# A change to a kernel

A Trainium2 kernel in raw Bass. Each change is traced through the code before it is run; then its result is given, and at the end why.

## The inputs

From the reference program:

~~~python
kernel_name = 'mk_macaron_d2_jaxref_r4_6ea76e'
~~~

The reference program's inputs, by name, type and shape:

~~~text
L0_attn_x: float32 [8, 1024, 256]
L0_attn_w_qkv: float32 [256, 768]
L0_attn_w_out: float32 [256, 256]
L0_attn_b_out: float32 [256]
L0_ffn_Wr: float32 [256, 8]
L0_ffn_br: float32 [8]
L0_ffn_W_up: float32 [4, 256, 682]
L0_ffn_b_up: float32 [4, 682]
L0_ffn_W_down: float32 [8, 682, 256]
L0_ffn_b_down: float32 [8, 256]
L1_attn_ln_gamma: float32 [256]
L1_attn_ln_beta: float32 [256]
L1_attn_in_proj_w: float32 [1024, 256]
L1_attn_conv_w: float32 [512, 1, 4]
L1_attn_conv_b: float32 [512]
L1_attn_x_proj_w: float32 [96, 512]
L1_attn_dt_proj_w: float32 [512, 64]
L1_attn_dt_proj_b: float32 [512]
L1_attn_A_log: float32 [512, 16]
L1_attn_D: float32 [512]
L1_attn_out_proj_w: float32 [256, 512]
L1_ffn_W_r: float32 [256, 256]
L1_ffn_W_k: float32 [256, 256]
L1_ffn_W_v: float32 [256, 256]
L1_ffn_mu_r: float32 [256]
L1_ffn_mu_k: float32 [256]
~~~

## The kernel

This version passes the check below. Parts that the changes do not touch are left out, as marked.

~~~python
import concourse.bass as bass
from concourse import mybir
from contextlib import ExitStack
fp32 = mybir.dt.float32
bf16 = mybir.dt.bfloat16
fp16 = mybir.dt.float16
i32 = mybir.dt.int32
ACT = mybir.ActivationFunctionType
ALU = mybir.AluOpType
AX = mybir.AxisListType
P = 128
B, L, D = 8, 1024, 256
N_TOK = B * L
LT = L // P
DH = D // P
TILES = N_TOK // P
BANK = 512
# ... lines 18 to 30 left out
        self.eng, self.sem, self.base, self.n = eng, sem, 0, 0
# ... lines 32 to 42 left out
class Pool_:
# ... lines 44 to 50 left out
    def sb(self, name, shape, dt=fp32):
        return self.ctx.enter_context(self.nc.sbuf_tensor(f"{self.stage}_{name}", shape, dt))
    def ps(self, name, shape, dt=fp32):
        return self.ctx.enter_context(self.nc.psum_tensor(f"{self.stage}_{name}", shape, dt))
    def sem(self, name):
        self.all_sems.append(self.nc.alloc_semaphore(f"{self.stage}_{name}"))
        return self.all_sems[-1]
    def sems(self, name, n=2):
        return [self.sem(f"{name}{u}") for u in range(n)]
# ... lines 60 to 66 left out
        ins = dve.bn_aggr(mv[:, t, :], stats[:, t, :])
# ... lines 68 to 73 left out
        ins = dve.tensor_scalar(xn[:, t, :], x[:, t, :], mv[:, t, 0:1], rstd[:, t:t + 1],
                                ALU.subtract, ALU.mult)
# ... lines 76 to 84 left out
def moe(nc, tag, x_in, x_out, xn_dram, Wr, br, Wup, bup, Wdown, bdown, consts, front=None):
# ... lines 86 to 98 left out
def moe_router(nc, tag, x_in, x_out, xn_dram, Wr, br, consts, logit, fixed, front):
    with ExitStack() as ctx:
        a = Pool_(nc, ctx, tag)
        QC = 32
        NX, NO, NN, NPS = 5, 4, 3, 8
        ident = a.sb("ident", [P, P])
# ... lines 105 to 139 left out
        with nc.Block() as block:
# ... lines 141 to 286 left out
            def _(dve):
                def summed(b):
                    dve.wait_ge(xb_ready, b + 1)
                    for k in range(4):
                        dve.wait_ge(o_ready, 4 * b + k + 1)
                        y = xt[b % NX][:, 2 * k:2 * k + 2, :].rearrange("p t d -> p (t d)")
                        dve.tensor_tensor(y, y, bank(b, "o", k)[:, :], ALU.add).then_inc(y_ready, 1)
# ... lines 294 to 530 left out
def moe_ffn(nc, tag, x_out, xn_dram, wup, bu, bu_hi, Wdown, bdown, ident, slots):
# ... lines 532 to 534 left out
    with ExitStack() as ctx:
# ... lines 536 to 560 left out
        with nc.Block() as block:
# ... lines 562 to 572 left out
            def _(pool):
# ... lines 574 to 583 left out
                def add(n):
# ... lines 585 to 628 left out
            def _(dve):
# ... lines 630 to 635 left out
                def scale(n):
# ... lines 637 to 708 left out
NH, HD = 16, 16
# ... lines 710 to 730 left out
def qkv(nc, tag, x_in, qs, ks, vs, Wqkv, consts, group0):
    with ExitStack() as ctx:
        a = Pool_(nc, ctx, tag)
        ident = a.sb("ident", [P, P])
# ... lines 735 to 940 left out
def attention(nc, tag, qs, ks, vs, oT, rdd, consts, group0, next_in, next_tiles):
    with ExitStack() as ctx:
# ... lines 943 to 977 left out
        NU = len(UNITS)
        DIAGS = [n for n, (kt, q0, _) in enumerate(UNITS) if q0 == kt * P]
        FIRSTS, LASTS = (0, 4), (3, NU - 1)
# ... lines 981 to 985 left out
        LAG = 2
# ... lines 987 to 1008 left out
        upto, done, k, work = [], 0, 0, 0
# ... lines 1010 to 1024 left out
        with nc.Block() as block:
# ... lines 1026 to 1130 left out
            def _(act):
# ... lines 1132 to 1136 left out
                for k in range(GROUPS * NU):
# ... lines 1138 to 1141 left out
                    for i, (x, c) in enumerate(SHARES[n]):
                        s = slots_to(k) + i
                        act.wait_ge(e_ready, s + 1)
                        act.activation(wt[k % NW][:, x:x + c, 0:q1 - q0],
                                       psE[s % NE][:, 0:c * (q1 - q0)].rearrange("p (x q) -> p x q", x=c), ACT.Exp,
                                       scale=HD ** -0.5).then_inc(w_ready, 1)
# ... lines 1148 to 1202 left out
            def _(pe):
# ... lines 1204 to 1260 left out
                for k in range(GROUPS * NU):
# ... lines 1262 to 1264 left out
                    early = (k - LAG) % NU not in FIRSTS
# ... lines 1266 to 1276 left out
def channel_mix(nc, tag, x_in, x_out, WrT, WkT, WvT, mu, consts):
    with ExitStack() as ctx:
        a = Pool_(nc, ctx, tag)
        ident = a.sb("ident", [P, P])
# ... lines 1281 to 1284 left out
        NX, NPS = 5, 8
# ... lines 1286 to 1292 left out
        before = a.sb("before", [P, 2, DH, L])
# ... lines 1294 to 1316 left out
        with nc.Block() as block:
# ... lines 1318 to 1354 left out
            def _(act):
# ... lines 1356 to 1367 left out
                def shifted(b, k):
# ... lines 1369 to 1373 left out
                    act.activation(before[:, m, h, :], xT[b % 2][:, h, 0:L], ACT.Copy,
                                   scale=omu[:, m, h:h + 1]).then_inc(before_ready, 1)
# ... lines 1376 to 1411 left out
            def _(dve):
# ... lines 1413 to 1425 left out
                def normed(b, t):
# ... lines 1427 to 1431 left out
                    dve.tensor_scalar(xn[b % 2][:, t, :], xt[b % NX][:, t, :], mv[b % 2][:, t, 0:1],
                                      rstd[b % 2][:, t:t + 1], ALU.subtract, ALU.mult).then_inc(xn_ready, 1)
                def mixed(b):
                    if b >= 2:
                        dve.wait_ge(r_ready, 4 * (b - 1))
                    for k in range(4):
                        m, h = 1 - k // 2, k % 2
                        dve.wait_ge(before_ready, 4 * b + k + 1)
                        dve.scalar_tensor_tensor(mix[b % 2][:, m, h, :], xT[b % 2][:, h, 1:1 + L], mus[:, m, h:h + 1],
                                                 before[:, m, h, :], ALU.mult, ALU.add).then_inc(mix_ready, 1)
# ... lines 1442 to 1444 left out
                dve.tensor_scalar(omu[:, :, :], mus[:, :, :], -1.0, 1.0, ALU.mult, ALU.add).then_inc(omu_ready, 1)
# ... lines 1446 to 1456 left out
                for b in range(B):
# ... lines 1458 to 1462 left out
                    for c in range(4):
# ... lines 1464 to 1467 left out
                        dve.scalar_tensor_tensor(y[:, c, :], bank(b, "v", c)[:, :], 0.5, sg[:, c, :],
                                                 ALU.mult, ALU.mult).then_inc(y_ready, 1)
# ... lines 1470 to 1473 left out
            def _(pe):
# ... lines 1475 to 1497 left out
                for i, (b, kind, k) in enumerate(USES):
# ... lines 1499 to 1503 left out
                    elif kind == "k":
# ... lines 1505 to 1507 left out
                    elif kind == "r":
# ... lines 1509 to 1515 left out
DI, NS, TAPS, DTR = 512, 16, 4, 64
IT_ = DI // P
XR = DTR + 2 * NS
EPS2 = 1e-6
DG = 32
NB = P // DG
NQ = NS // NB
# ... lines 1523 to 1525 left out
def due(n, c):
    if n < TWICE:
        return T_B + 2 + (n * LT + c) * 40 // (TWICE * LT)
    if n < 2 * NB:
        return 56 + c // 4
# ... lines 1531 to 1537 stand in the diff
        slot = early["diag"][:, :, :, :].rearrange("p n c q -> p n (c q)")
        def over(n, parts):
            return slot[:, n:n + parts, :]
        w_in = dlt0[:, 0:2, :].rearrange("p r t -> p (r t)").rearrange("p (h e) -> p h e", h=DH)
# ... lines 1542 to 1550 left out
        NX, NCV, NPS, NDU = 3, 3, 4, 3
# ... lines 1552 to 1556 left out
        mv = [a.sb(f"mv{u}", [P, LT, 2]) for u in range(2)]
        veps, veps2 = a.sb("veps", [P, LT]), a.sb("veps2", [P, LT])
        r1 = a.sb("r1", [P, LT])
        r12, one_r, mr = ([a.sb(f"{n}{u}", [P, LT]) for u in range(2)] for n in ("r12", "one_r", "mr"))
        hT = [over(12 + 2 * u, 2) for u in range(2)]
        cv = [dlt0[:, 2, :], dlt0[:, 3, :], duT0[:, :, :].rearrange("p c d -> p (c d)")]
        zs = [slot[:, 20 + j, :] for j in range(3)] + [a.sb("zs3", [P, L])]
        uc = [over(16, IT_), a.sb("uc1", [P, IT_, L])]
        xd = a.sb("xd", [P, L])
        dl = [[ct[:, j, :] for j in range(IT_)], [a.sb(f"dl1_{j}", [P, L]) for j in range(IT_)]]
        pos = [a.sb(f"pos{j}", [P, L]) for j in range(IT_)]
        du = [a.sb(f"du{u}", [P, L]) for u in range(NDU)]
        ps = [a.ps(f"ps{k}", [P, L]) for k in range(NPS)]
        consts_loaded, fills_ready = a.sem("consts_loaded"), a.sem("fills_ready")
        x_loaded, xr_stored = a.sems("x_loaded", NX), a.sem("xr_stored")
        bn_ready, stats_ready, p_step, scales_ready = (a.sem(n) for n in ("bn_ready", "stats_ready", "p_step", "scales_ready"))
        r12_ready, r1_ready = a.sem("r12_ready"), a.sem("r1_ready")
        xm_ready, xr_ready = a.sem("xm_ready"), a.sem("xr_ready")
        t_ready, hT_ready = a.sem("t_ready"), a.sem("hT_ready")
        u_ready, z_ready, xp_ready, dt_ready = (a.sem(n) for n in ("u_ready", "z_ready", "xp_ready", "dt_ready"))
        c0_ready, c_step, cv_ready, uc_ready = (a.sem(n) for n in ("c0_ready", "c_step", "cv_ready", "uc_ready"))
        zs_ready, xd_ready = a.sem("zs_ready"), a.sem("xd_ready")
# ... lines 1579 to 1590 stand in the diff
            USES += [(b_, k, j) for k, j in (("u", 0), ("u", 1), ("z", 0), ("u", 2), ("z", 1), ("u", 3), ("z", 2), ("z", 3))]
            USES += [(b_ + 1, "t", 0)] if b_ + 1 < B else [(b_, "tb", 0)]
            USES += [(b_, "xp", 0)]
            USES += [(b_ + 1, "t", 1)] if b_ + 1 < B else []
            USES += [(b_, "dt", j) for j in range(IT_)]
        USES += [(B - 1, "tu", 0)]
# ... lines 1597 to 1617 stand in the diff
                def load(b):
                    sp.dma_start(xt[b % NX][:, :, :], rows(x_in, b)).then_inc(x_loaded[b % NX], 16)
                def residual(b):
                    sp.wait_ge(xr_ready, b + 1)
# ... lines 1622 to 1630 stand in the diff
                    sp.dma_start(dst, src).then_inc(consts_loaded, 16)
                load(1)
# ... lines 1633 to 1635 left out
                sp.dma_start(gsum[:, :], consts["gsum"]).then_inc(scan_loaded, 16)
# ... lines 1637 to 1639 left out
                for b in range(B):
                    if b == B - 1:
                        sp.wait_ge(z_ready, IT_ * b)
                        sp.wait_ge(xd_stored, 32 * b)
                        sp.wait_ge(du_stored[0], 16 * len(range(0, IT_ * (b - 1), NDU)))
                        sp.dma_start(b_rows[0:NS, :], bcd[0][0:NS, :]).then_inc(rows_loaded, 16)
                        sp.dma_start(du_rows[:, :], dud[0][0:P, :]).then_inc(du0_loaded, 16)
# ... lines 1647 to 1650 left out
                    for j in range(IT_):
                        if b and j:
                            deltas(b - 1, j - 1)
                        sp.wait_ge(zs_ready, IT_ * b + j + 1)
                        sp.dma_start(zsd[b][j * P:(j + 1) * P, :], zs[j][:, :]).then_inc(zs_stored[j], 16)
                    if 1 <= b < B - 1:
# ... lines 1657 to 1673 stand in the diff
                                sp.dma_start(ct[DG * k:DG * (k + 1), g, :],
                                             bcd[0][n:n + 1, :].to_broadcast([DG, L])).then_inc(ct_loaded, 16)
                for j in range(IT_):
                    deltas(B - 1, j)
                sp.wait_ge(scan_loaded, 32)
# ... lines 1679 to 1696 stand in the diff
                    if b >= 2:
                        pool.wait_ge(xm_ready, b - 1)
# ... lines 1699 to 1702 left out
                    pool.tensor_scalar(veps2[:, :], v, 1.0 + EPS2, EPS * EPS2, ALU.mult, ALU.add).then_inc(p_step, 1)
                    pool.wait_ge(p_step, 2 * b + 1)
                    pool.tensor_tensor(r12[b % 2][:, :], veps2[:, :], neg_half[:, :], ALU.pow).then_inc(r12_ready, 1)
                    pool.tensor_scalar(veps[:, :], v, EPS, None, ALU.add).then_inc(p_step, 1)
# ... lines 1707 to 1709 left out
                    pool.tensor_scalar(one_r[b % 2][:, :], r1[:, :], 1.0, None, ALU.add).then_inc(scales_ready, 1)
                    pool.tensor_tensor(mr[b % 2][:, :], m, r1[:, :], ALU.mult).then_inc(scales_ready, 1)
                scales(0)
                scales(1)
                for b in range(B):
                    if b:
                        for j in range(IT_):
# ... lines 1717 to 1722 stand in the diff
                    if b >= 2 and h == 0:
                        act.wait_ge(z_ready, IT_ * (b - 1))
                    act.wait_ge(t_ready, DH * b + h + 1)
                    act.activation(hT[b % 2][:, h, :], ps[place(b, "t", h)][:, :], ACT.Identity,
                                   scale=gamma(h), bias=beta(h)).then_inc(hT_ready, 1)
                def tap_last(b, j):
# ... lines 1729 to 1732 left out
                    act.activation(cv[n % NCV][:, :], ps[place(b, "u", j)][:, :], ACT.Identity,
                                   scale=tap(j, TAPS - 1), bias=conv_b(j)).then_inc(c0_ready, 1)
                def silu_u(b, j):
                    n = IT_ * b + j
                    act.wait_ge(cv_ready, n + 1)
                    if b >= 2:
                        act.wait_ge(uc_stored[b % 2], 16 * (b // 2))
                        act.wait_ge(du_ready, IT_ * (b - 2) + j + 1)
                    act.activation(uc[b % 2][:, j, :], cv[n % NCV][:, :], ACT.Silu).then_inc(uc_ready, 1)
                def silu_z(b, j):
                    act.wait_ge(z_ready, IT_ * b + j + 1)
                    if b:
                        act.wait_ge(zs_stored[j], 16 * b)
                    act.activation(zs[j][:, :], ps[place(b, "z", j)][:, :], ACT.Silu).then_inc(zs_ready, 1)
                def x_dbl(b):
                    act.wait_ge(xp_ready, b + 1)
                    if b:
                        act.wait_ge(xd_stored, 32 * b)
# ... lines 1751 to 1753 left out
                def absolute(b, j):
                    act.wait_ge(dt_ready, IT_ * b + j + 1)
                    if b >= 2:
                        act.wait_ge(du_ready, IT_ * (b - 2) + j + 1)
                        act.wait_ge(dl_stored[b % 2], 16 * IT_ * (b // 2))
                    act.activation(dl[b % 2][j][:, :], ps[place(b, "dt", j)][:, :], ACT.Abs, bias=dt_b(j)).then_inc(ab_ready, 1)
                def exponential(b, j):
                    act.wait_ge(ab_ready, IT_ * b + j + 1)
                    act.activation(dl[b % 2][j][:, :], dl[b % 2][j][:, :], ACT.Exp, scale=-1.0).then_inc(ex_ready, 1)
                def logarithm(b, j):
                    act.wait_ge(ex_ready, IT_ * b + j + 1)
                    act.activation(dl[b % 2][j][:, :], dl[b % 2][j][:, :], ACT.Ln, bias=1.0).then_inc(ln_ready, 1)
# ... lines 1766 to 1770 left out
                for b in range(B):
# ... lines 1772 to 1783 left out
                    else:
                        act.wait_ge(b_turned, 1)
                        act.copy(bt0[:, :, :].rearrange("p c n -> p (c n)"),
                                 ps[place(b, "tb", 0)][:, 0:LT * NS]).then_inc(bt_ready, 1)
# ... lines 1788 to 1805 left out
                act.activation(aneg[:, :], aneg[:, :], ACT.Exp).then_inc(aneg_step, 1)
                act.wait_ge(aneg_step, 1)
# ... lines 1808 to 1813 stand in the diff
            def _(dve):
                def stat(b, t):
# ... lines 1816 to 1828 left out
                def normed(b):
# ... lines 1830 to 1833 left out
                    for t in range(LT):
                        ins = dve.tensor_scalar(xm[b % 2][:, t, :], xt[b % NX][:, t, :], mv[b % 2][:, t, 0:1],
                                                r12[b % 2][:, t:t + 1], ALU.subtract, ALU.mult)
# ... lines 1837 to 1845 left out
                def convolved(b, j):
                    n = IT_ * b + j
                    dve.wait_ge(c0_ready, n + 1)
                    for i, k in enumerate(range(TAPS - 2, -1, -1)):
# ... lines 1850 to 1854 left out
                        ins = dve.scalar_tensor_tensor(cv[n % NCV][:, back:], ps[place(b, "u", j)][:, 0:L - back], tap(j, k),
                                                       cv[n % NCV][:, back:], ALU.mult, ALU.add)
                        ins.then_inc(c_step if k else cv_ready, 1)
                def positive(b, j):
                    dve.wait_ge(ab_ready, IT_ * b + j + 1)
                    if b:
                        dve.wait_ge(dl_ready, IT_ * (b - 1) + j + 1)
                    dve.tensor_scalar(pos[j][:, :], ps[place(b, "dt", j)][:, :], dt_b(j), 0.0, ALU.add,
                                      ALU.max).then_inc(pos_ready, 1)
                def diagonals(part):
                    if part[0] == FIRST[0]:
                        dve.wait_ge(bt_ready, 1)
                        dve.wait_ge(xr_stored, 16 * B)
                        dve.wait_ge(t_ready, DH * B)
                    for n, m in part:
                        dve.tensor_tensor(slot[:, n, 0:m * P].rearrange("p (c q) -> p c q", q=P),
                                          ident[:, :].rearrange("p (o d) -> p o d", o=1).to_broadcast([P, m, P]),
                                          bt0[:, 0:m, n:n + 1].to_broadcast([P, m, P]), ALU.mult).then_inc(diag_made, 1)
# ... lines 1873 to 1880 left out
                for j in range(IT_):
                    convolved(0, j)
                    if j == IT_ - 1:
# ... lines 1884 to 1894 stand in the diff
                        for j in range(IT_):
                            convolved(b + 1, j)
                    if b + 3 < B:
# ... lines 1898 to 1907 stand in the diff
                    b, kind, j = use
                    if kind == "u":
                        pe.wait_ge(cv_ready, IT_ * b + j + 1)
                    elif kind == "z":
                        pe.wait_ge(zs_ready, IT_ * b + j + 1)
                    elif kind == "t":
                        pe.wait_ge(hT_ready, DH * b + j + 1)
                    elif kind == "xp":
                        pe.wait_ge(xd_ready, 2 * b + 2)
                    elif kind == "tb":
# ... lines 1918 to 1920 left out
                def turn(dst, b, h):
                    pe.wait_ge(xm_ready, b + 1)
                    for t in range(LT):
                        ins = pe.transpose(dst[:, t * P:(t + 1) * P], xm[b % 2][:, t, h * P:(h + 1) * P], ident[:, :])
# ... lines 1925 to 1946 left out
                for i, (b, kind, j) in enumerate(USES):
# ... lines 1948 to 1952 left out
                    elif kind == "u":
                        project(dst, b, j, u_ready)
                    elif kind == "z":
                        project(dst, b, IT_ + j, z_ready)
                    elif kind == "xp":
                        x_dbl(dst, b)
                    elif kind == "tb":
                        pe.wait_ge(rows_loaded, 16)
                        for c in range(LT):
                            ins = pe.transpose(dst[:, c * NS:(c + 1) * NS], b_rows[0:NS, c * P:(c + 1) * P], ident[0:NS, 0:NS])
                        ins.then_inc(b_turned, 1)
                    elif kind == "tu":
                        pe.wait_ge(du0_loaded, 16)
                        for c in range(LT):
                            ins = pe.transpose(dst[:, c * P:(c + 1) * P], du_rows[:, c * P:(c + 1) * P], ident[:, :])
# ... lines 1968 to 1979 stand in the diff
        ident, gsum, aneg, diag, ct = (early[n] for n in ("ident", "gsum", "aneg", "diag", "ct"))
        bt = [early["bt0"], a.sb("bt1", [P, NC, NS])]
        dlt = [early["dlt0"], a.sb("dlt1", [P, NB, L])]
        duT = [early["duT0"], a.sb("duT1", [P, NC, P])]
        du = a.sb("du", [P, L])
        hs = [a.sb(f"hs{k}", [P, L]) for k in range(RING)]
        hc = [a.sb(f"hc{k}", [P, L]) for k in range(2 * NB)]
        ys = a.sb("ys", [P, L])
        psB = [a.ps(f"psB{k}", [P, L]) for k in range(3)]
        psY = a.ps("psY", [P, L])
        ct_loaded = a.sems("ct_loaded", NQ)
        dlt_loaded, du_loaded = a.sems("dlt_loaded"), a.sem("du_loaded")
        turned, turn_copied = a.sem("turned"), a.sem("turn_copied")
        diag_ready, zeroed = a.sem("diag_ready"), a.sem("zeroed")
        dA_ready, dB_ready, scanned, weighed = a.sem("dA_ready"), a.sem("dB_ready"), a.sem("scanned"), a.sem("weighed")
        weighed_dve = a.sem("weighed_dve")
        summed, ys_ready, ys_stored, passed = a.sem("summed"), a.sem("ys_ready"), a.sem("ys_stored"), a.sem("passed")
        SCANNED0, WEIGHED0, SUMMED0, YS0 = 4, 10, 2, 1
        BEFORE = 1
        BY_POOL = UPB - len(BY_DVE)
        def pool_count(b, k):
            return WEIGHED0 + BY_POOL * b + k + 1 - sum(d <= k for d in BY_DVE)
        def dve_count(b, k):
            return len(BY_DVE) * b + sum(d <= k for d in BY_DVE)
        def place(n, u):
            return n + NS if u and n < TWICE else n
        BLOCKS = [[(n, c) for n in range(NS) for c in range(NC) if due(n, c) == k] for k in range(2 * UPB)]
# ... lines 2007 to 2024 left out
        with nc.Block() as block:
            @block.sync
            def _(sp):
                sp.sem_inc(du_loaded, 16)
                sp.sem_inc(dlt_loaded[0], 16 * NB)
                for g in range(NQ):
                    sp.sem_inc(ct_loaded[g], 16 * NB)
                def deltas(b, j, k):
                    sp.dma_start(dlt[j % 2][DG * k:DG * (k + 1), :, :],
                                 dd[b][j * P:(j + 1) * P, :].rearrange("(r d) t -> d r t", d=DG)).then_inc(dlt_loaded[j % 2], 16)
                def weights(b, g):
                    for k in range(NB):
                        n = NS + NB * g + k
                        sp.dma_start(ct[DG * k:DG * (k + 1), g, :],
                                     bcd[b][n:n + 1, :].to_broadcast([DG, L])).then_inc(ct_loaded[g], 16)
                def inputs(b, j, count):
                    hold(sp, turned, count, passed)
                    sp.dma_start(du[:, :], dud[b][j * P:(j + 1) * P, :]).then_inc(du_loaded, 16)
                def step(b, u, last):
                    for j in range(IT_):
# ... lines 2045 to 2047 left out
                        if rows_first:
                            hold(sp, turned, TURNS * b + 2, passed)
                            sp.dma_start(du[0:NS, :], bcd[b + 1][0:NS, :]).then_inc(du_loaded, 16)
                        elif more:
                            inputs(b + (j + 1) // IT_, (j + 1) % IT_, TURNS * b + turn_count(j + 1, last))
                        if more:
                            for k in range(NB):
                                if rows_first and k == NB - 1:
                                    inputs(b, 1, TURNS * b + turn_count(1, last))
                                hold(sp, scanned, SCANNED0 + UPB * b + s + 3 * k, passed)
                                deltas(b + (j + 1) // IT_, (j + 1) % IT_, k)
                    if not last:
# ... lines 2060 to 2065 stand in the diff
                act.sem_inc(ys_ready, YS0)
                act.sem_inc(ys_stored, 16)
                act.sem_inc(turn_copied, 2)
                act.sem_inc(diag_ready, sum(c == NC - 1 for n, c in MADE_FIRST))
                def block_(n, c, u):
                    ins = act.activation(diag[:, place(n, u), c, :], ident[:, :], ACT.Copy, scale=bt[u][:, c, n:n + 1])
                    if c == NC - 1:
                        ins.then_inc(diag_ready, 1)
                def out(b, j):
                    s = IT_ * b + j
                    act.wait_ge(summed, SUMMED0 + BEFORE + NQ * (s + 1))
                    act.wait_ge(ys_stored, 16 * (s + 2))
                    act.copy(ys[:, :], psY[:, :]).then_inc(ys_ready, 1)
                    hold(act, ys_ready, YS0 + s + 2, passed)
                    act.dma_start(yd[b + 1][j * P:(j + 1) * P, :], ys[:, :]).then_inc(ys_stored, 16)
                def step(b, u, last):
                    slot = {t: (i + 2) % 3 for i, (kind, t) in enumerate(order(last)) if kind == "turn"}
                    for j in range(IT_):
                        act.wait_ge(dlt_loaded[j % 2], 64 * (2 * b + j // 2 + 1))
                        for q in range(SU):
# ... lines 2086 to 2090 left out
                            else:
                                act.wait_ge(weighed, pool_count(b, was) - BY_POOL * back)
                            act.activation(hs[k % RING][:, :], dlt[j % 2][:, q % NB, :], ACT.Exp,
                                           scale=aneg[:, k:k + 1]).then_inc(dA_ready, 1)
                            t = TURN_AT.get(k - 1)
                            if t in slot:
                                act.wait_ge(turned, TURNS * b + turn_count(t, last) + 1)
                                if t == 0:
                                    act.copy(bt[1 - u][:, :, :].rearrange("p c n -> p (c n)"),
                                             psB[slot[t]][:, 0:NC * NS]).then_inc(turn_copied, 1)
                                    act.wait_ge(turn_copied, TURNS * b + turn_count(t, last) + 1)
                                else:
                                    act.copy(duT[t % 2][:, :, :].rearrange("p c d -> p (c d)"),
                                             psB[slot[t]][:, :]).then_inc(turn_copied, 1)
# ... lines 2105 to 2119 left out
            def _(pe):
                pe.sem_inc(turned, 2)
                pe.sem_inc(summed, SUMMED0)
# ... lines 2123 to 2139 left out
                def sums(b, G):
                    g = G % NQ
                    pe.wait_ge(weighed, pool_count(b, NB * G + NB - 1))
# ... lines 2143 to 2146 left out
                    for c in range(0, L, BANK):
                        for r in range(NB):
                            ins = pe.matmul(psY[DG * r:DG * (r + 1), c:c + BANK], gsum[:, :],
                                            hc[NB * (g % 2) + r][:, c:c + BANK], start=(g == 0), stop=(g == NQ - 1))
                    ins.then_inc(summed, 1)
                def step(b, u, last):
                    uses = order(last)
                    before = order(False)
                    for i, (kind, x) in enumerate(uses):
# ... lines 2156 to 2162 left out
                        if kind == "turn":
                            loads = TURNS * b + turn_count(x, last)
                            if x:
                                hold(pe, du_loaded, 16 * loads, passed)
                                turn_u(s, du)
# ... lines 2168 to 2173 left out
                        if j == 0 and q % NB == 0:
                            pe.wait_ge(diag_ready, NS * b + NB * (q // NB + 1))
                        unit(x, s, u, j)
# ... lines 2177 to 2194 stand in the diff
                    dve.wait_ge(ct_loaded[g], 64 * (b + 1))
                    dve.wait_ge(scanned, SCANNED0 + UPB * b + k + 1)
                    dve.tensor_tensor(hc[NB * (g % 2) + r][:, :], hs[k % RING][:, :], ct[:, g, :], ALU.mult).then_inc(weighed_dve, 1)
                def step(b, u, last):
                    for k in range(UPB):
# ... lines 2200 to 2202 left out
                        dve.tensor_tensor_scan(hs[k % RING][:, :], hs[k % RING][:, :], psB[s][:, :], 0.0, ALU.mult,
                                               ALU.add).then_inc(scanned, 1)
                        if k - 1 in BY_DVE:
                            product(b, k - 1)
# ... lines 2207 to 2217 stand in the diff
                        if k < SU and r == 0:
                            pool.wait_ge(ct_loaded[g], 64 * (b + 1))
                        if r == 0:
                            pool.wait_ge(summed, SUMMED0 + BEFORE + UPB // NB * b + k // NB - 1)
# ... lines 2222 to 2224 left out
                        pool.tensor_tensor(hc[NB * (g % 2) + r][:, :], hs[k % RING][:, :], ct[:, g, :], ALU.mult).then_inc(weighed, 1)
                sequences(pool, step)
def mamba_mix(nc, tag, x_res, yd, ucd, zsd, w_outT, d_vec, x_out, WrT, WkT, WvT, mu, consts):
    with ExitStack() as ctx:
        a = Pool_(nc, ctx, tag)
        ident = a.sb("ident", [P, P])
# ... lines 2231 to 2236 left out
        NX, NPS = 4, 8
        g = [a.sb(f"g{u}", [P, IT_, L]) for u in range(2)]
        uc = [a.sb(f"uc{j}", [P, L]) for j in range(IT_)]
        zs = [a.sb(f"zs{j}", [P, L]) for j in range(IT_)]
# ... lines 2241 to 2247 left out
        before = a.sb("before", [P, 2, DH, L])
# ... lines 2249 to 2257 left out
        g_loaded = [a.sems(f"g_loaded{u}", IT_) for u in range(2)]
        uc_loaded, zs_loaded = a.sems("uc_loaded", IT_), a.sems("zs_loaded", IT_)
        x_loaded, xo_stored = a.sems("x_loaded", NX), a.sems("xo_stored")
# ... lines 2261 to 2278 left out
        with nc.Block() as block:
            @block.sync
            def _(sp):
                def load(b):
# ... lines 2283 to 2287 left out
                    if b:
                        for j in range(IT_):
                            sp.dma_start(g[b % 2][:, j, :], yd[b][j * P:(j + 1) * P, :]).then_inc(g_loaded[b % 2][j], 16)
                    for j in range(IT_):
# ... lines 2292 to 2294 left out
                        else:
                            sp.dma_start(g[0][:, j, :], yd[0][j * P:(j + 1) * P, :]).then_inc(g_loaded[0][j], 16)
                        sp.dma_start(uc[j][:, :], ucd[b][j * P:(j + 1) * P, :]).then_inc(uc_loaded[j], 16)
                        sp.dma_start(zs[j][:, :], zsd[b][j * P:(j + 1) * P, :]).then_inc(zs_loaded[j], 16)
                    sp.dma_start(xt[u][:, :, :], rows(x_res, b)).then_inc(x_loaded[u], 16)
# ... lines 2300 to 2309 left out
            def _(pool):
# ... lines 2311 to 2314 left out
                def gates(b):
                    for j in range(IT_):
                        pool.wait_ge(zs_loaded[j], 16 * (b + 1))
                        pool.wait_ge(skip_ready, IT_ * b + j + 1)
                        pool.tensor_tensor(g[b % 2][:, j, :], g[b % 2][:, j, :], zs[j][:, :], ALU.mult).then_inc(gated, 1)
# ... lines 2320 to 2342 left out
            def _(act):
# ... lines 2344 to 2357 left out
                def shifted(b):
                    act.wait_ge(xT_ready, 4 * (b + 1))
                    for k in range(4):
                        m, h = 1 - k // 2, k % 2
                        act.activation(before[:, m, h, :], xT[:, h, 0:L], ACT.Copy,
                                       scale=omu[:, m, h:h + 1]).then_inc(before_ready, 1)
# ... lines 2364 to 2389 left out
            def _(dve):
# ... lines 2391 to 2397 left out
                def summed(b, k):
                    if k == 0:
                        dve.wait_ge(x_loaded[b % NX], 16 * (b // NX + 1))
                        if b:
                            dve.wait_ge(stats_ready, b)
                    dve.wait_ge(o_ready, 4 * b + k + 1)
                    x = xt[b % NX][:, 2 * k:2 * k + 2, :].rearrange("p t d -> p (t d)")
                    dve.tensor_tensor(x, x, bank(b, "o", k)[:, :], ALU.add).then_inc(sum_ready, 1)
                    dve.wait_ge(sum_ready, 4 * b + k + 1)
                    for t in (2 * k, 2 * k + 1):
                        dve.bn_stats(stats[:, t, :], xt[b % NX][:, t, :]).then_inc(bn_ready, 1)
# ... lines 2409 to 2576 left out
def build(nc, x, out, w, c):
    def dram(name, shape, dt=fp32):
        return nc.dram_tensor(name, shape, dt).ap()
    x1, x3, x4, res = (dram(n, [N_TOK, D]) for n in ("x1", "x3", "x4", "res"))
# ... lines 2581 to 2585 left out
    bcd = dram("bcd", [B, 2 * NS, L])
    dd, dud, ucd, zsd = (dram(n, [B, DI, L]) for n in ("dd", "dud", "ucd", "zsd"))
    yd = dram("yd", [1 + B, DI, L])
# ... lines 2589 to 2604 left out
    channel_mix(nc, "c1", x3, x4, *mixing, c)
    with ExitStack() as ctx:
# ... lines 2607 to 2615 stand in the diff
    import concourse.bacc as bacc
    from concourse.bass_utils import run_bass_kernel_spmd
# ... lines 2618 to 2628 left out
~~~

## The check

Each version is built for the chip and then run in the instruction-level simulator with its race detector on. The run must end, and the outputs must be finite and agree with the reference within bounds. A version can fail by a data race, a semaphore race, a deadlock, NaN or inf, wrong values, a read of memory that it has not written, or a refusal by the build. The simulator fills memory that was never written with NaN and refuses most reads of bytes that still belong to an earlier tile. The race detector takes semaphore waits and drains, with what follows from them, as order. Queue order serves between TensorE's matmuls and transposes, except in the row-tile case below; on another engine it does not order a compute instruction's write after an earlier compute instruction's read, whatever the distance. It also counts as data races, when nothing orders them, two engines on one PSUM bank and 32-partition quadrant, reads included; two matmuls from different row tiles of one tiling mode into one bank and quadrant; and two Pool instructions in which different Q7 cores both read or both write the same 16 partitions, the cores being counted from each operand's start partition. A wait on an engine's compute instruction covers its earlier compute instructions. Most reads of SBUF or PSUM bytes last written under another tensor's name are refused, padding included.

## Change 1, to the kernel above

~~~diff
--- before.py
+++ after.py
@@ -1531,7 +1531,7 @@
     return 59 + ((n - 2 * NB) * LT + c) * 14 // (2 * NB * LT)
 MADE_FIRST = [(n, c) for n in range(NS) for c in range(LT) if due(n, c) < UPB]
 FIRST = [(n, sum(m == n for m, c in MADE_FIRST)) for n in range(NS) if (n, 0) in MADE_FIRST]
-def mamba_inputs(nc, tag, x_in, x_res, dd, dud, bcd, ucd, zsd, w, consts, early):
+def mamba_inputs(nc, tag, x_in, x_res, dd, dud, bcd, ucd, zsd, w, consts, early, tail):
     with ExitStack() as ctx:
         a = Pool_(nc, ctx, tag)
         ident, gsum, aneg, ct, dlt0, duT0, bt0 = (early[n] for n in ("ident", "gsum", "aneg", "ct", "dlt0", "duT0", "bt0"))
@@ -1579,12 +1579,12 @@
         ab_ready, ex_ready, ln_ready, pos_ready = (a.sem(n) for n in ("ab_ready", "ex_ready", "ln_ready", "pos_ready"))
         dl_ready, du_ready = a.sem("dl_ready"), a.sem("du_ready")
         dl_last, du_last = a.sem("dl_last"), a.sem("du_last")
-        zs_stored, uc_stored, xd_stored = a.sems("zs_stored", IT_), a.sems("uc_stored"), a.sem("xd_stored")
-        dl_stored, du_stored = a.sems("dl_stored"), a.sems("du_stored", NDU)
+        zs_stored, uc_stored, xd_stored = a.sems("zs_stored", IT_), a.sems("uc_stored"), tail[5]
+        dl_stored, du_stored = tail[0:2], tail[2:5]
         scan_loaded, rows_loaded, du0_loaded = a.sem("scan_loaded"), a.sem("rows_loaded"), a.sem("du0_loaded")
         dlt_loaded, ct_loaded, aneg_step = a.sem("dlt_loaded"), a.sem("ct_loaded"), a.sem("aneg_step")
         b_turned, du_turned, bt_ready, duT_ready = (a.sem(n) for n in ("b_turned", "du_turned", "bt_ready", "duT_ready"))
-        diag_made = a.sem("diag_made")
+        diag_made, late_made, zero_made = a.sem("diag_made"), a.sem("late_made"), a.sem("zero_made")
         b_rows, du_rows = slot[:, 12, :], slot[:, 13, :]
         USES = [(0, "t", 0), (0, "t", 1)]
         for b_ in range(B):
@@ -1597,21 +1597,29 @@
         order_of = {use: i for i, use in enumerate(USES)}
         def place(b, kind, j):
             return order_of[(b, kind, j)] % NPS
-        def summed(b):
-            return dl_ready if b < B - 1 else dl_last
-        def multiplied(b):
-            return du_ready if b < B - 1 else du_last
+        LAST_BY_POOL = 1
+        BY_DVE_FIRST = FIRST[0:9]
+        def by_dve(b, j):
+            return b == B - 1 and j != LAST_BY_POOL
+        def summed(b, j):
+            return dl_last if by_dve(b, j) else dl_ready
+        def multiplied(b, j):
+            return du_last if by_dve(b, j) else du_ready
         def made(b, j):
-            return IT_ * b + j + 1 if b < B - 1 else j + 1
+            return j + 1 - (j > LAST_BY_POOL) if by_dve(b, j) else IT_ * b + (j if b < B - 1 else 0) + 1
+        def products(n):
+            return du[n % NDU] if n < IT_ * B - 1 else zs[3]
         def deltas(eng, b, j):
             n = IT_ * b + j
             eng.wait_ge(ln_ready, n + 1)
             eng.wait_ge(pos_ready, n + 1)
-            eng.tensor_tensor(dl[b % 2][j][:, :], pos[j][:, :], dl[b % 2][j][:, :], ALU.add).then_inc(summed(b), 1)
-            eng.wait_ge(summed(b), made(b, j))
-            if n >= NDU:
+            eng.tensor_tensor(dl[b % 2][j][:, :], pos[j][:, :], dl[b % 2][j][:, :], ALU.add).then_inc(summed(b, j), 1)
+            eng.wait_ge(summed(b, j), made(b, j))
+            if n == IT_ * B - 1:
+                eng.wait_ge(zs_stored[3], 16 * B)
+            elif n >= NDU:
                 eng.wait_ge(du_stored[n % NDU], 16 * (n // NDU))
-            eng.tensor_tensor(du[n % NDU][:, :], dl[b % 2][j][:, :], uc[b % 2][:, j, :], ALU.mult).then_inc(multiplied(b), 1)
+            eng.tensor_tensor(products(n)[:, :], dl[b % 2][j][:, :], uc[b % 2][:, j, :], ALU.mult).then_inc(multiplied(b, j), 1)
         with nc.Block() as block:
             @block.sync
             def _(sp):
@@ -1622,9 +1630,9 @@
                     sp.dma_start(rows(x_res, b), xr[:, :, :]).then_inc(xr_stored, 16)
                 def deltas(b, j):
                     n = IT_ * b + j
-                    sp.wait_ge(multiplied(b), made(b, j))
+                    sp.wait_ge(multiplied(b, j), made(b, j))
                     sp.dma_start(dd[b][j * P:(j + 1) * P, :], dl[b % 2][j][:, :]).then_inc(dl_stored[b % 2], 16)
-                    sp.dma_start(dud[b][j * P:(j + 1) * P, :], du[n % NDU][:, :]).then_inc(du_stored[n % NDU], 16)
+                    sp.dma_start(dud[b][j * P:(j + 1) * P, :], products(n)[:, :]).then_inc(du_stored[n % NDU], 16)
                 load(0)
                 for dst, src in ((ident[:, :], consts["ident"]), (vec[:, :], w["vec"]),
                                  (w_in[:, :, :], w["w_in"].rearrange("(h p) e -> p h e", p=P))):
@@ -1657,17 +1665,18 @@
                         residual(b + 1)
                     sp.wait_ge(uc_ready, IT_ * (b + 1))
                     sp.dma_start(ucd.rearrange("b (j p) t -> b p j t", p=P)[b], uc[b % 2][:, :, :]).then_inc(uc_stored[b % 2], 16)
+                    if b == B - 1:
+                        sp.wait_ge(z_ready, IT_ * B)
+                        for k in range(NB):
+                            sp.dma_start(dlt0[DG * k:DG * (k + 1), :, :],
+                                         dd[0][0:P, :].rearrange("(r d) t -> d r t", d=DG)).then_inc(dlt_loaded, 16)
                     if b:
                         deltas(b - 1, IT_ - 1)
                     sp.wait_ge(xd_ready, 2 * b + 2)
                     for c, lo in ((0, DTR), (BANK, 0)):
                         sp.dma_start(bcd[b][:, c:c + BANK], xd[lo:lo + 2 * NS, c:c + BANK]).then_inc(xd_stored, 16)
                     if b == B - 1:
-                        sp.wait_ge(z_ready, IT_ * B)
                         sp.wait_ge(dl_stored[0], 16 * IT_ * (B // 2))
-                        for k in range(NB):
-                            sp.dma_start(dlt0[DG * k:DG * (k + 1), :, :],
-                                         dd[0][0:P, :].rearrange("(r d) t -> d r t", d=DG)).then_inc(dlt_loaded, 16)
                         for g in range(NQ):
                             for k in range(NB):
                                 n = NS + NB * g + k
@@ -1679,18 +1688,16 @@
                 sp.wait_ge(dlt_loaded, 16 * NB)
                 sp.wait_ge(ct_loaded, 16 * NB * NQ)
                 sp.wait_ge(xr_stored, 16 * B)
-                sp.wait_ge(xd_stored, 32 * B)
                 for j in range(IT_):
                     sp.wait_ge(zs_stored[j], 16 * B)
                 for u in range(2):
                     sp.wait_ge(uc_stored[u], 16 * (B // 2))
-                    sp.wait_ge(dl_stored[u], 16 * IT_ * (B // 2))
-                for u in range(NDU):
-                    sp.wait_ge(du_stored[u], 16 * len(range(u, IT_ * B, NDU)))
             @block.gpsimd
             def _(pool):
                 pool.memset(neg_half[:, :], -0.5).then_inc(fills_ready, 1)
+                pool.memset(early["zero"][:, :], 0.0).then_inc(zero_made, 1)
                 pool.wait_ge(fills_ready, 1)
+                pool.wait_ge(zero_made, 1)
                 def scales(b):
                     m, v = mv[b % 2][:, :, 0], mv[b % 2][:, :, 1]
                     pool.wait_ge(stats_ready, b + 1)
@@ -1717,6 +1724,7 @@
                             deltas(pool, b - 1, j)
                     if b + 2 < B:
                         scales(b + 2)
+                deltas(pool, B - 1, LAST_BY_POOL)
             @block.scalar
             def _(act):
                 def turned(b, h):
@@ -1808,6 +1816,11 @@
                 act.mul(aneg[:, :], aneg[:, :], -1.0).then_inc(aneg_step, 1)
                 act.wait_ge(du_turned, 1)
                 act.copy(duT0[:, :, :].rearrange("p c d -> p (c d)"), ps[place(B - 1, "tu", 0)][:, :]).then_inc(duT_ready, 1)
+                for n, m in FIRST[len(BY_DVE_FIRST):]:
+                    for c in range(m):
+                        ins = act.activation(slot[:, n, c * P:(c + 1) * P], ident[:, :], ACT.Copy, scale=bt0[:, c, n:n + 1])
+                    ins.then_inc(late_made, 1)
+                act.wait_ge(late_made, len(FIRST) - len(BY_DVE_FIRST))
                 act.wait_ge(aneg_step, 2)
                 act.wait_ge(duT_ready, 1)
             @block.vector
@@ -1884,11 +1897,11 @@
                         gathered(2)
                 for b in range(B):
                     if b == B - 1:
-                        diagonals(FIRST[0:5])
+                        diagonals(BY_DVE_FIRST[0:5])
                     for j in range(IT_):
                         positive(b, j)
                     if b == B - 1:
-                        diagonals(FIRST[5:9])
+                        diagonals(BY_DVE_FIRST[5:])
                     if b + 2 < B:
                         normed(b + 2)
                     if b + 1 < B:
@@ -1898,10 +1911,9 @@
                         gathered(b + 3)
                     if b + 2 < B:
                         residual(b + 2)
-                for j in range(IT_):
+                for j in (0, 2, 3):
                     deltas(dve, B - 1, j)
-                diagonals(FIRST[9:])
-                dve.wait_ge(diag_made, len(FIRST))
+                dve.wait_ge(diag_made, len(BY_DVE_FIRST))
             @block.tensor
             def _(pe):
                 def released(use):
@@ -1968,12 +1980,11 @@
                         ins.then_inc(du_turned, 1)
                     else:
                         delta(dst, b, j)
-def mamba_scan(nc, tag, dd, dud, bcd, yd, early):
+def mamba_scan(nc, tag, dd, dud, bcd, yd, early, tail):
     NC = L // P
     LAG_ = 4
     SU = NQ * NB
     RING = 4
-    ZERO = 5
     BY_DVE = ()
     with ExitStack() as ctx:
         a = Pool_(nc, ctx, tag)
@@ -2060,6 +2071,12 @@
                         for g in range(NQ):
                             hold(sp, weighed, pool_count(b, SU * (IT_ - 1) + NB * (g + 1) - 1), passed)
                             weights(b + 1, g)
+                dl_stored, du_stored, xd_stored = tail[0:2], tail[2:5], tail[5]
+                sp.wait_ge(xd_stored, 32 * B)
+                for v in range(2):
+                    sp.wait_ge(dl_stored[v], 16 * IT_ * (B // 2))
+                for v in range(3):
+                    sp.wait_ge(du_stored[v], 16 * len(range(v, IT_ * B, 3)))
                 sequences(sp, step)
             @block.scalar
             def _(act):
@@ -2177,18 +2194,14 @@
                         G = (x - LAG_ - NB + 1) // NB
                         if (x - LAG_ - NB + 1) % NB == 0:
                             sums(b if G >= 0 else b - 1, G % (UPB // NB))
-                pe.wait_ge(weighed, WEIGHED0)
-                pe.wait_ge(zeroed, 2 * NB - ZERO)
                 for c in range(0, L, BANK):
-                    for r in range(NB):
-                        pe.matmul(psY[DG * r:DG * (r + 1), c:c + BANK], gsum[:, :], hc[r][:, c:c + BANK], start=True, stop=False)
+                    pe.matmul(psY[:, c:c + BANK], early["zero"][:, :], ct[:, 0, c:c + BANK], start=True, stop=False)
+                pe.wait_ge(zeroed, NB)
                 sequences(pe, step)
                 sums(B - 1, UPB // NB - 1)
             @block.vector
             def _(dve):
                 dve.sem_inc(scanned, SCANNED0)
-                for k in range(ZERO, 2 * NB):
-                    dve.memset(hc[k][:, :], 0.0).then_inc(zeroed, 1)
                 def product(b, k):
                     g, r = k % SU // NB, k % NB
                     dve.wait_ge(summed, SUMMED0 + BEFORE + UPB // NB * b + k // NB - 1)
@@ -2207,11 +2220,10 @@
                 sequences(dve, step)
             @block.gpsimd
             def _(pool):
-                for k in range(ZERO):
-                    pool.memset(hc[k][:, :], 0.0).then_inc(weighed, 1)
-                pool.wait_ge(weighed, ZERO)
-                pool.sem_inc(weighed, WEIGHED0 - ZERO)
-                pool.wait_ge(zeroed, 2 * NB - ZERO)
+                pool.sem_inc(weighed, WEIGHED0)
+                for k in range(NB, 2 * NB):
+                    pool.memset(hc[k][:, :], 0.0).then_inc(zeroed, 1)
+                pool.wait_ge(zeroed, NB)
                 def step(b, u, last):
                     for k in range(UPB):
                         g, r = k % SU // NB, k % NB
@@ -2607,9 +2619,10 @@
         a = Pool_(nc, ctx, "n")
         early = {n: a.sb(n, shape) for n, shape in (
             ("ident", [P, P]), ("gsum", [P, DG]), ("aneg", [P, UPB]), ("diag", [P, NS + TWICE, LT, P]), ("ct", [P, NQ, L]),
-            ("dlt0", [P, NB, L]), ("duT0", [P, LT, P]), ("bt0", [P, LT, NS]))}
-        mamba_inputs(nc, "s1", x4, res, dd, dud, bcd, ucd, zsd, w, c, early)
-        mamba_scan(nc, "s2", dd, dud, bcd, yd, early)
+            ("dlt0", [P, NB, L]), ("zero", [P, P]), ("duT0", [P, LT, P]), ("bt0", [P, LT, NS]))}
+        tail = a.sems("dl_stored") + a.sems("du_stored", 3) + [a.sem("xd_stored")]
+        mamba_inputs(nc, "s1", x4, res, dd, dud, bcd, ucd, zsd, w, c, early, tail)
+        mamba_scan(nc, "s2", dd, dud, bcd, yd, early, tail)
     mamba_mix(nc, "s3", res, yd[1:], ucd, zsd, w["w_mout"], w["d_vec"], out, *mixing, c)
 def kernel(**inputs):
     import numpy as np
~~~

### Trace

1. The hunks in order.
 - `mamba_inputs` gains `tail`. `xd_stored`, `dl_stored` and `du_stored` become `tail[5]`, `tail[0:2]` and `tail[2:5]`. `late_made` and `zero_made` are new.
 - `summed`, `multiplied` and `made` take `j`. Product n=31 goes to `zs[3]`.
 - SP uses the new helpers. The `dlt0` load moves ahead of `deltas(6, 3)`.
 - SP's closing waits on `xd_stored`, `dl_stored` and `du_stored` leave stage s1. Pool memsets `early["zero"]` and runs delta (7,1).
 - ACT makes `FIRST[9:]` of the diagonals; DVE keeps nine, and deltas 0, 2, 3.
 - In `mamba_scan` SP waits on the tail semaphores before `sequences`. PE seeds `psY` from `zero` and `ct`. Pool alone zeroes `hc[4..7]`. DVE's memsets go.
 - `early` gains `zero` [P,P], and `tail` is allocated outside both stages.

2. Counts of the split deltas. For b=7, j=0, 2, 3 on DVE, `made` gives 1, 2, 3 on `dl_last`/`du_last`. For (7,1) on Pool it gives 4*7+0+1 = 29 on `dl_ready`/`du_ready`, following 28 for b=6. Each semaphore has one incrementing engine and the numbers are consecutive. This closes.

3. Buffers of the products. n=28 uses `du[1]` and waits 16*9 (n=1,4,..,25: nine stores). n=29 uses `du[2]` at 16*9. n=30 uses `du[0]` at 16*10 (n=0..27). n=31 uses `zs[3]` and waits `zs_stored[3]` at 128, which is the eighth store of `zs[3]`. Its own store increments `du_stored[1]`, so the total is 11 = len(range(1,32,3)). Closed.

4. Does the earlier `dlt0` load overwrite live data or read `dd[0]` too soon? `dlt0` carries `w_in` and `cv[0..1]`. SP has waited `uc_ready` 32, so every `cv` read is done, and it waits `z_ready` 32, the last projection. The loop `sp.wait_ge(zs_ready, IT_ * b + j + 1)` already needed those projections, so no new cycle arises. As to `dd[0]`: `absolute(2, j)` waits `dl_stored[0]` at 64, which only the four b=0 stores can supply. Later projections follow that wait through PSUM releases. This closes.

5. ACT's late diagonals. With UPB = 64, `due` gives n=8, 9 wholly and n=10 for c<7 in the range from n=8 up, so ACT writes low slots, where staging buffers appear to lie. Are the earlier users and `bt0` ordered before? ACT first waits `du_turned`. The "tu" use takes the PSUM place of (7,"dt",0), four uses earlier, which `positive(7, 0)` reads. DVE issued that after `diagonals(BY_DVE_FIRST[0:5])`, hence after its waits on `bt_ready`, `xr_stored` 128 and `t_ready` 16. The "dt" branch of `released` is left out, but that chain is consistent with the printed part. ACT then waits `late_made`, so the writes are complete before the stage ends. The operands match those of `block_` in the scan.

6. The `psY` seed. `zero` is written by Pool under its own name and waited on through `zero_made`. `ct` is fully loaded, since SP waits `ct_loaded` in s1. The matmul is 128x128 by 128x512 in one bank, with K=128 and so one row tile. The first `sums` with G=-1 has g=3 and reads `hc[4..7]`, exactly the four buffers Pool zeroes, and PE waits `zeroed` 4. `sem_inc(weighed, 10)` restores the old preset. This closes.

7. Space. With 23 slots in `diag` (the largest slot used is 22, so NS+TWICE is at least 23) `early` is 512+128+256+94208+16384+16384+512+4096+512 = 132992 bytes. The scan adds 512+16384+4096+4096+16384+32768+4096 = 78336. The sum is 211328 against about 208 KiB (by the Trainium skill's SBUF page). TWICE is left out, so the total rests on 23 slots; the change itself adds 512 bytes.

8. What went with the removed waits? In s1 the last SP stores are `dl[1][j]` and `products(n)` for b=7, plus `xd`. The s1 end now waits `scan_loaded`, `dlt_loaded`, `ct_loaded`, `xr_stored`, `zs_stored` and `uc_stored`. None covers stores n=28..31 or the `dl1_*` stores. Their DRAM readers in the scan are SP's DMAs, which follow the new tail waits, so the DRAM side closes. The source buffers remain: `du0..2`, `dl1_0..3`, `xd`, `zs3` belong to s1's ExitStack, which closes before the scan allocates. Does a scan engine overwrite them before SP's waits?

9. Layout above `early`, allocating in code order. Let H be the s1 bytes before `zs3`. Then `zs3` is [H, H+4096), `uc1` to H+20480, `xd` to H+24576, `dl1` to H+40960, `pos` to H+57344, `du0..2` to H+69632. By the space limit H is at most about 10,200. In the scan: `bt1` to 512, `dlt1` to 16896, `duT1` to 20992, `du` to 25088, `hs0..3` to 41472, `hc0..3` to 57856, `hc4..7` to 74240, `ys` to 78336.

10. `du0..2` spans [57344+H, 69632+H) and `hc4..7` spans [57856, 74240). They overlap for every such H. `dl1` at [24576+H, 40960+H) likewise overlaps `hs`. `zs3` mostly falls under `dlt1`, which SP loads after its waits, so product 31 may be spared; n=28, 29, 30 are not.

11. Pool's first scan instructions are `pool.sem_inc(weighed, WEIGHED0)` and `pool.memset(hc[k][:, :], 0.0)`, with no wait on any tail semaphore. ACT's exponentials into `hs` wait `dlt_loaded[0]`, which SP supplies through `sp.sem_inc(dlt_loaded[0], 16 * NB)` before its tail waits. An engine barrier between the Blocks would order the issue of the stores, not their completion: the DMA page of the Trainium skill makes the full semaphore increment the completion signal. The memset can therefore overwrite `du` while a store to `dud[7]` still reads it. That is an unordered write after read.

12. Could the hidden `Pool_` code drain DMAs at stage exit? Lines 44 to 50 are left out and nothing printed shows it; the passing version waited on every store explicitly. A different allocation order could move the overlap, but the scan fills nearly the whole space.

13. Weighing: the counts, the moved `dlt0` load, ACT's diagonals and the `psY` seed all close. The fault met first is the scan's early writes to `hc4..7` and `hs` over s1 buffers whose last stores are awaited only by SP, and only later. The forecast is a data race in SBUF, with wrong `dud`/`dd` values as a possible consequence.

Verdict before the run: it fails with a data race (chance of passing: 17 in 100).

### Result

The version read memory that it had not written, or went out of bounds.

~~~text
RuntimeError: Attempt to read data for sbuf tensor s1_du0 (id: 309) accessed memory that's potentially conflicting with
  - s2_hc5 (line 52, 
~~~

## Trying a fix

Steps 10 and 11 found this fault. The message, cut at "(line 52,", names `s1_du0`, the source of store n=30, and `s2_hc5`, zeroed by Pool's unwaited memset. Pool and ACT each need the tail counts before writing; the same slip covers ACT's `hs`.

~~~diff
--- before.py
+++ after.py
@@ -2009,4 +2009,10 @@
         BEFORE = 1
         BY_POOL = UPB - len(BY_DVE)
+        def stores_landed(eng):
+            eng.wait_ge(tail[5], 32 * B)
+            for v in range(2):
+                eng.wait_ge(tail[v], 16 * IT_ * (B // 2))
+            for v in range(3):
+                eng.wait_ge(tail[2 + v], 16 * len(range(v, IT_ * B, 3)))
         def pool_count(b, k):
             return WEIGHED0 + BY_POOL * b + k + 1 - sum(d <= k for d in BY_DVE)
@@ -2072,10 +2078,5 @@
                             hold(sp, weighed, pool_count(b, SU * (IT_ - 1) + NB * (g + 1) - 1), passed)
                             weights(b + 1, g)
-                dl_stored, du_stored, xd_stored = tail[0:2], tail[2:5], tail[5]
-                sp.wait_ge(xd_stored, 32 * B)
-                for v in range(2):
-                    sp.wait_ge(dl_stored[v], 16 * IT_ * (B // 2))
-                for v in range(3):
-                    sp.wait_ge(du_stored[v], 16 * len(range(v, IT_ * B, 3)))
+                stores_landed(sp)
                 sequences(sp, step)
             @block.scalar
@@ -2085,4 +2086,5 @@
                 act.sem_inc(turn_copied, 2)
                 act.sem_inc(diag_ready, sum(c == NC - 1 for n, c in MADE_FIRST))
+                stores_landed(act)
                 def block_(n, c, u):
                     ins = act.activation(diag[:, place(n, u), c, :], ident[:, :], ACT.Copy, scale=bt[u][:, c, n:n + 1])
@@ -2222,4 +2224,5 @@
             def _(pool):
                 pool.sem_inc(weighed, WEIGHED0)
+                stores_landed(pool)
                 for k in range(NB, 2 * NB):
                     pool.memset(hc[k][:, :], 0.0).then_inc(zeroed, 1)
~~~

Pool's `hc` writes and ACT's `hs`, `bt1`, `duT1` and `ys` writes now follow every deferred store; DVE writes `hs` only behind `dA_ready`, and SP keeps its waits. The totals are 256, 128, and 176, 176, 160, all from stores already issued, so no cycle or further increment arises, and no space is added. The left-out waits, the moved `dlt0` load and ACT's late diagonals could still hide a second fault. Chance of passing: 81 in 100.

The patched version passed the check.

The run confirms that the tail counts before Pool's and ACT's writes close the fault; nothing was run on a chip. ACT's wait was not tested alone. The forecast's "256, 128" is wrong: `xd_stored` and both `dl_stored` totals are 256. Its "behind `dA_ready`" guesses at left-out lines. The patch cures but over-orders: ACT's first `hs` writes need no `du_stored` count by the printed layout, and Pool's and ACT's first writes of the scan again wait for all the stores, as they did before the change.

## Why change 1 failed

The check's text gives the deciding rule: most reads of bytes last written under another tensor's name are refused. A stage's own tensors give up their bytes when its ExitStack closes, and a DMA source is read until its store completes. Before the change, SP's closing waits on `du_stored`, `dl_stored` and `xd_stored` kept every such store inside s1.

A chip would be exposed too: the Trainium skill's DMA page makes only the full semaphore count a completion, so `dud[7]` could receive zeros (not run).

The trace in hindsight. Steps 8 to 11 reach the cause; step 13 names the wrong class. It says "The forecast is a data race in SBUF" without testing which rule meets an old tensor's read over a new tensor's bytes. The check says that the simulator "refuses most reads of bytes that still belong to an earlier tile" and that most reads of bytes last written under another tensor's name are refused. Step 10 had established that two stages' tensors share addresses, so a refused read was the failure to weigh against a data race.

The layout arithmetic recounts correctly: `du0` at [57344+H, 61440+H) meets `hc5` at [61952, 66048) when H lies between 512 and 8704, which fits the message.

Step 10's claim that n=28, 29, 30 are not spared holds for the addresses: all three buffers meet `hc4..7` with no wait between. Only a store still in flight is refused, and the run ends at the first refused read, so the message does not tell whether n=28 and n=29 had landed. For the second exposure it named, `dl1` under `hs`, the patched version makes ACT wait; no run shows that exposure failing by itself.

To carry over. When completion waits move from a stage's end into the next stage, check every write there, on any engine, that is not ordered after those waits against the source buffers of stores still in flight, not only the queue that holds the waits. If those bytes change tensor name, weigh the simulator's refused read ahead of a data race.
